# FP8 quantisation and output tail rebalanced across ScalarE, GpSimd and VectorE, with a third rounding buffer and the weight quantisation moved later

A Trainium2 kernel in raw Bass, reviewed for correctness before it was run.

## The reference

~~~python
import numpy as np
import jax
import jax.numpy as jnp
def _softmax(x, axis=-1):
    return jax.nn.softmax(x, axis=axis)
def _gelu(x):
    return jax.nn.gelu(x, approximate=True)
def _silu(x):
    return jax.nn.silu(x)
def _sigmoid(x):
    return jax.nn.sigmoid(x)
def _layernorm(x, axis=-1, eps=1e-05):
    m = jnp.mean(x, axis=axis, keepdims=True)
    v = jnp.var(x, axis=axis, keepdims=True)
    return (x - m) / jnp.sqrt(v + eps)
def _scatter_add(tgt, idx, src, axis=0):
    return tgt.at[idx].add(src)
def _segment_sum(src, seg, n):
    return jax.ops.segment_sum(src, seg, n)
kernel_name = 'mk_audio_tower_d1_tok_audfeat512_r4_70044e'
def setup_inputs(seed: int=0):
    np.random.seed(seed)
    _w = jnp.asarray
    def _rec_inputs():
        import jax
        import jax.numpy as jnp
        _rk = jax.random.key(seed)
        x = 7.22013e-05 + 1.00017 * jax.random.normal(jax.random.fold_in(_rk, 1), (32, 750, 8), jnp.float32)
        return x
    x = _rec_inputs()
    def _L0_tok_setup():
        import jax, jax.numpy as jnp
        import numpy as np
        PATCH_LENGTH = 16
        STRIDE = 8
        D_MODEL = 128
        N_FEATURES = 8
        key = jax.random.key(seed)
        kx, kw, kb = jax.random.split(key, 3)
        x = jax.random.normal(kx, (64, 1024, N_FEATURES), dtype=jnp.float32)
        in_dim = PATCH_LENGTH * N_FEATURES
        bound = 1.0 / np.sqrt(in_dim)
        W = jax.random.uniform(kw, (in_dim, D_MODEL), dtype=jnp.float32, minval=-bound, maxval=bound)
        b = jax.random.uniform(kb, (D_MODEL,), dtype=jnp.float32, minval=-bound, maxval=bound)
        return {'x': x, 'W': W, 'b': b}
    _L0_tok_all = _L0_tok_setup()
    _L0_tok_in = {k: v for k, v in _L0_tok_all.items() if k in ('W', 'b')}
    del _L0_tok_all
    def _L0_attn_setup():
        import jax, jax.numpy as jnp
        import numpy as np
        S_DIM = 128
        E_DIM = 256
        SQRT_S = 128.0 ** 0.5
        EPS = 1e-05
        def _rope(x):
            S = x.shape[1]
            half = x.shape[-1] // 2
            pos = jnp.arange(S, dtype=jnp.float32)
            inv_freq = 10000.0 ** (jnp.arange(half, dtype=jnp.float32) / half)
            sinus = pos[:, None, None] * inv_freq[None, None, :]
            sin, cos = (jnp.sin(sinus), jnp.cos(sinus))
            x1, x2 = (x[..., :half], x[..., half:])
            return jnp.concatenate([x1 * cos - x2 * sin, x2 * cos + x1 * sin], axis=-1)
        key = jax.random.key(seed)
        ks = jax.random.split(key, 8)
        B, S, H = (64, 128, 128)
        uv_dim = 2 * E_DIM + S_DIM
        lim = (6.0 / (H + uv_dim)) ** 0.5
        return {'x': jax.random.normal(ks[0], (B, S, H), dtype=jnp.float32), 'ln_g': jnp.ones((1,), dtype=jnp.float32), 'uv_w': jax.random.uniform(ks[1], (uv_dim, H), minval=-lim, maxval=lim, dtype=jnp.float32), 'uv_b': jnp.zeros((uv_dim,), dtype=jnp.float32), 'gamma': jax.random.uniform(ks[2], (2, S_DIM), dtype=jnp.float32), 'beta': jax.random.uniform(ks[3], (2, S_DIM), dtype=jnp.float32), 'w_bias': jax.random.uniform(ks[4], (2 * S - 1,), dtype=jnp.float32), 'o_w': jax.random.normal(ks[5], (H, E_DIM), dtype=jnp.float32) * 0.02, 'o_b': jnp.zeros((H,), dtype=jnp.float32)}
    _L0_attn_all = _L0_attn_setup()
    _L0_attn_in = {k: v for k, v in _L0_attn_all.items() if k in ('ln_g', 'uv_w', 'uv_b', 'gamma', 'beta', 'w_bias', 'o_w', 'o_b')}
    del _L0_attn_all
    def _L0_ffn_setup():
        import jax, jax.numpy as jnp
        import numpy as np
        FP8_MAX = 448.0
        K, N = (128, 128)
        key = jax.random.key(seed)
        kx, kw = jax.random.split(key)
        x = jax.random.normal(kx, (8, 2048, K), dtype=jnp.float32)
        weight = jax.random.normal(kw, (K, N), dtype=jnp.float32) * 0.02
        return {'x': x, 'weight': weight}
    _L0_ffn_all = _L0_ffn_setup()
    _L0_ffn_in = {k: v for k, v in _L0_ffn_all.items() if k in ('weight',)}
    del _L0_ffn_all
    return {'x': x, 'L0_tok_W': _L0_tok_in['W'], 'L0_tok_b': _L0_tok_in['b'], 'L0_attn_ln_g': _L0_attn_in['ln_g'], 'L0_attn_uv_w': _L0_attn_in['uv_w'], 'L0_attn_uv_b': _L0_attn_in['uv_b'], 'L0_attn_gamma': _L0_attn_in['gamma'], 'L0_attn_beta': _L0_attn_in['beta'], 'L0_attn_w_bias': _L0_attn_in['w_bias'], 'L0_attn_o_w': _L0_attn_in['o_w'], 'L0_attn_o_b': _L0_attn_in['o_b'], 'L0_ffn_weight': _L0_ffn_in['weight']}
def reference(x, L0_tok_W, L0_tok_b, L0_attn_ln_g, L0_attn_uv_w, L0_attn_uv_b, L0_attn_gamma, L0_attn_beta, L0_attn_w_bias, L0_attn_o_w, L0_attn_o_b, L0_ffn_weight):
    import jax
    import jax.numpy as jnp
    def _L0_tok_ref(x, W, b):
        import jax, jax.numpy as jnp
        import numpy as np
        PATCH_LENGTH = 16
        STRIDE = 8
        D_MODEL = 128
        N_FEATURES = 8
        B, L, C = x.shape
        n_patches = (L - PATCH_LENGTH) // STRIDE + 1
        starts = jnp.arange(n_patches) * STRIDE
        idx = starts[:, None] + jnp.arange(PATCH_LENGTH)[None, :]
        patches = x[:, idx, :]
        patches = patches.reshape(B, n_patches, PATCH_LENGTH * C)
        out = jnp.einsum('bnk,kd->bnd', patches, W) + b
        return out
    def _L0_attn_ref(x, ln_g, uv_w, uv_b, gamma, beta, w_bias, o_w, o_b):
        import jax, jax.numpy as jnp
        import numpy as np
        S_DIM = 128
        E_DIM = 256
        SQRT_S = 128.0 ** 0.5
        EPS = 1e-05
        def _rope(x):
            S = x.shape[1]
            half = x.shape[-1] // 2
            pos = jnp.arange(S, dtype=jnp.float32)
            inv_freq = 10000.0 ** (jnp.arange(half, dtype=jnp.float32) / half)
            sinus = pos[:, None, None] * inv_freq[None, None, :]
            sin, cos = (jnp.sin(sinus), jnp.cos(sinus))
            x1, x2 = (x[..., :half], x[..., half:])
            return jnp.concatenate([x1 * cos - x2 * sin, x2 * cos + x1 * sin], axis=-1)
        B, S, H = x.shape
        norm = jnp.linalg.norm(x, axis=-1, keepdims=True) * H ** (-0.5)
        xn = x / jnp.maximum(norm, EPS) * ln_g
        act = jax.nn.silu(xn @ uv_w.T + uv_b)
        u = act[..., :E_DIM]
        v = act[..., E_DIM:2 * E_DIM]
        base = act[..., 2 * E_DIM:]
        base = base[:, :, None, :] * gamma + beta
        base = _rope(base)
        q, k = (base[:, :, 0, :], base[:, :, 1, :])
        qk = jnp.einsum('bsd,btd->bst', q, k)
        idx = jnp.arange(S)[None, :] - jnp.arange(S)[:, None] + (S - 1)
        qk = qk + w_bias[idx]
        kernel = jnp.square(jax.nn.relu(qk / SQRT_S))
        out = u * jnp.einsum('bst,bte->bse', kernel, v)
        out = out @ o_w.T + o_b
        return out + x
    def _L0_ffn_ref(x, weight):
        import jax, jax.numpy as jnp
        import numpy as np
        FP8_MAX = 448.0
        K, N = (128, 128)
        B, S, _ = x.shape
        x2d = x.reshape(-1, K)
        x_amax = jnp.max(jnp.abs(x2d))
        x_scale = FP8_MAX / jnp.maximum(x_amax, 1e-12)
        x_fp8 = jnp.clip(x2d * x_scale, -FP8_MAX, FP8_MAX).astype(jnp.float8_e4m3fn)
        w_amax = jnp.max(jnp.abs(weight))
        w_scale = FP8_MAX / jnp.maximum(w_amax, 1e-12)
        w_fp8 = jnp.clip(weight.T * w_scale, -FP8_MAX, FP8_MAX).astype(jnp.float8_e4m3fn)
        res = jnp.matmul(x_fp8.astype(jnp.float32), w_fp8.astype(jnp.float32).T)
        out = res * (1.0 / x_scale * (1.0 / w_scale))
        return out.reshape(B, S, N).astype(x.dtype)
    h = _L0_tok_ref(x, L0_tok_W, L0_tok_b)
    h = h + _L0_attn_ref(_layernorm(h, axis=-1), L0_attn_ln_g, L0_attn_uv_w, L0_attn_uv_b, L0_attn_gamma, L0_attn_beta, L0_attn_w_bias, L0_attn_o_w, L0_attn_o_b)
    h = h + _L0_ffn_ref(_layernorm(h, axis=-1), L0_ffn_weight)
    return h
_drawn_inputs = setup_inputs
def setup_inputs(seed=0):
    import zlib
    import numpy as np
    out = dict(_drawn_inputs(seed))
    spreads = {'L0_attn_uv_b': (0.0, 0.1), 'L0_attn_o_b': (0.0, 0.1)}
    factors = {'L0_attn_w_bias': 8.0}
    for name, (base, spread) in spreads.items():
        noise = np.random.default_rng([zlib.crc32(name.encode()), seed]).standard_normal(out[name].shape)
        drawn = base * np.exp(spread * noise) if base else spread * noise
        out[name] = jnp.asarray(drawn.astype(out[name].dtype))
    for name, factor in factors.items():
        out[name] = (out[name] * factor).astype(out[name].dtype)
    return out
~~~

## The kernel before

This version passed the check below.

Parts that the change does not touch are left out, as marked.

~~~python
import numpy as np
import concourse.bass as bass
import concourse.mybir as mybir
from concourse.alu_op_type import AluOpType as ALU
from contextlib import ExitStack
F32 = mybir.dt.float32
F32R = mybir.dt.float32r
BF16 = mybir.dt.bfloat16
I32 = mybir.dt.int32
ACT = mybir.ActivationFunctionType
AX = mybir.AxisListType.X
SEQS, FRAMES, CHANNELS = 32, 750, 8
PATCH, STRIDE = 16, 8
S = (FRAMES - PATCH) // STRIDE + 1
D = 128
E = 256
GB = 4
G = SEQS // GB
T = GB * S
TILE = (0, 128, T - 128)
NT = len(TILE)
REPEAT = 2 * 128 - TILE[2]
EPS = 1e-5
FP8_MAX = 448.0
EXPONENT_BITS = 0x7F800000
LEAST_EXPONENT = 2.0 ** -6
ROUNDER = 1.5 * 2.0 ** 20
ROUND_LEAST = ROUNDER * LEAST_EXPONENT
BY_ACT = 2
(C_BU0, C_BU1, C_BBASE, C_GQ, C_GK, C_BQ, C_BK, C_GQS, C_GKS, C_BQS, C_BKS, C_LNG, C_BBASES) = range(13)
NCOL = 13
R_B, R_OB, R_VB, NROW = 0, D, 2 * D, 2 * D + E
FILL = (5, 6, 6, 10)
FOLD = 32
K_ID, K_COS, K_SIN, NCONST = 0, D, D + S, D + 2 * S
def build(nc, patches, tok_w, uv_t, o_t, ffn_w, cols, rows, bias_t, consts, out):
    ctx = ExitStack()
    with ctx:
        def sb(name, shape, dt=F32):
            return ctx.enter_context(nc.sbuf_tensor(name, shape, dt))
        def sem(name):
            return ctx.enter_context(nc.semaphore(name))
        wtok = sb("wtok", [D, D])
        wuv = sb("wuv", [D, 2 * E + D])
        wuvh, wuvl = sb("wuvh", [D, 2 * E + D], F32R), sb("wuvl", [D, 2 * E + D], F32R)
# ... lines 46 to 50 left out
        biasT = sb("biasT", [S, S])
        rowf = sb("rowf", [FOLD, NROW // FOLD])
        rowp = sb("rowp", [FOLD, 2, NROW // FOLD], F32R)
        row2 = sb("row2", [2, NROW], F32R)
        obias = sb("obias", [128, D])
        row1 = sb("row1", [1, D])
        ones2 = sb("ones2", [2, 128], F32R)
        zeros = sb("zeros", [128, 512], BF16)
        tq = sb("tq", [128, S])
        tk = sb("tk", [128, S])
        expo = sb("expo", [128, 2 * NT])
        warm = sb("warm", [128, 2])
        least = sb("least", [128, 1])
        ident = con[:, K_ID:K_ID + 128]
        xT = [sb(f"xT{p}", [D, T]) for p in (0, 1)]
        xn = [sb(f"xn{p}", [128, NT, D]) for p in (0, 1)]
        xnTh = [sb(f"xnTh{p}", [D, T], F32R) for p in (0, 1)]
        xnTl = [sb(f"xnTl{p}", [D, T], F32R) for p in (0, 1)]
        base = [sb(f"base{p}", [D, T]) for p in (0, 1)]
        bswp = [sb(f"bswp{p}", [D, T]) for p in (0, 1)]
        pcos = [sb(f"pcos{p}", [D, T]) for p in (0, 1)]
        psin = [sb(f"psin{p}", [D, T]) for p in (0, 1)]
        qT = [sb(f"qT{p}", [D, T]) for p in (0, 1)]
        kT = [sb(f"kT{p}", [D, T]) for p in (0, 1)]
        uT = [sb(f"uT{p}", [128, 2, T]) for p in (0, 1)]
# ... lines 76 to 88 left out
        nmra = [sb(f"nmra{p}", [128, NT]) for p in (0, 1)]
        rxg = sb("rxg", [128, NT])
        nmrx = sb("nmrx", [128, NT])
        h2 = sb("h2", [128, G * NT * D])
        yT = sb("yT", [D, G * T])
        amax = sb("amax", [128, G + 1])
        wmag = sb("wmag", [128, 8])
        xmag = sb("xmag", [128, 8])
        wexp = sb("wexp", [128, D], I32)
        wrnd = sb("wrnd", [128, 3, D])
        wq = sb("wq", [128, D], BF16)
        expn = [sb(f"expn{p}", [128, 2 * T], I32) for p in (0, 1)]
        magic = [sb(f"magic{p}", [128, 2 * T]) for p in (0, 1)]
        summed = [sb(f"summed{p}", [128, 2 * T]) for p in (0, 1)]
        yq = [sb(f"yq{p}", [128, 2 * T], BF16) for p in (0, 1)]
        zz = [sb(f"zz{p}", [128, NT * D]) for p in (0, 1)]
        bank = [ctx.enter_context(nc.psum_tensor(f"bank{i}", [128, 512], F32)) for i in range(8)]
        h_ps, tr_ps, ring, kv_ps, so_ps = (bank[0], bank[4]), bank[1], bank[2:4], bank[5:7], bank[7]
        ffn_ps = [ring, kv_ps]
        x_in = [sem(f"x_in{p}") for p in (0, 1)]
        tokw_in, uv_in, wo_in = sem("tokw_in"), sem("uv_in"), sem("wo_in")
        row_in, col_in, con_in, bias_in, ffnw_in = (sem(n) for n in ("row_in", "col_in", "con_in", "bias_in", "ffnw_in"))
        swapped = [sem(f"swapped{p}") for p in (0, 1)]
        setup, rows_ready, wq_ready = sem("setup"), sem("rows_ready"), sem("wq_ready")
        expo_ready, ones_ready, parts_ready = sem("expo_ready"), sem("ones_ready"), sem("parts_ready")
        half_scaled, obias_in, biased_ready = sem("half_scaled"), sem("obias_in"), sem("biased_ready")
        wswp_ready, swp_ready, swp_silu = sem("wswp_ready"), sem("swp_ready"), sem("swp_silu")
        wexp_ready, row1_in = sem("wexp_ready"), sem("row1_in")
        pow0_ready, resid_ready = sem("pow0_ready"), sem("resid_ready")
        zeros_ready, rest_ready, sum1_ready = sem("zeros_ready"), sem("rest_ready"), sem("sum1_ready")
        warm_ready, wuvh_ready, wuvl_ready = sem("warm_ready"), sem("wuvh_ready"), sem("wuvl_ready")
        wmax_part, wmax_all, xmax_part, xmax_all = (sem(n) for n in ("wmax_part", "wmax_all", "xmax_part", "xmax_all"))
        h_ready, xt_ready, ring_ready, qk_ready, kv_ready, o_ready, yt_ready, ffn_ready = (
            sem(n) for n in ("h_ready", "xt_ready", "ring_ready", "qk_ready", "kv_ready", "o_ready", "yt_ready", "ffn_ready"))
        res_ready, xn_ready, xnT_ready, silu_done, yT_ready, xs_ready, z_ready = (
            sem(n) for n in ("res_ready", "xn_ready", "xnT_ready", "silu_done", "yT_ready", "xs_ready",
                             "z_ready"))
        cos_ready, p_ready, pow1_ready, pow2_ready, kern_ready, yn_ready, out_ready = (
            sem(n) for n in ("cos_ready", "p_ready", "pow1_ready", "pow2_ready", "kern_ready", "yn_ready", "out_ready"))
        (raw1, mean1, guard1, powin1_ready, gain_ready, scale_ready, raw2, mean2, powin2_ready, offset2_ready,
# ... lines 129 to 161 left out
        FIRST, LOOP_FROM, LOOP_TO = -3, 1, 5
# ... lines 163 to 187 left out
        def _(sp):
            def load_x(g):
                sp.dma_start(xT[g.par][:, :], patches[:, bass.ts(g.n, T)]).then_inc(x_in[g.par], 16)
            load_x(Group(0, 0))
            sp.dma_start(rowf[:, :], rows).then_inc(row_in, 16)
            sp.dma_start(wuv[:, :], uv_t).then_inc(uv_in, 16)
            sp.dma_start(con[:, :], consts).then_inc(con_in, 16)
            load_x(Group(0, 1))
            sp.dma_start(col[:, :], cols).then_inc(col_in, 16)
            sp.dma_start(biasT[:, :], bias_t).then_inc(bias_in, 16)
            sp.dma_start(wo[:, :, :], o_t.rearrange("(c p) d -> p c d", p=128)).then_inc(wo_in, 16)
            sp.dma_start(obias[:, :], rows[R_OB * FOLD // NROW:(R_OB + D) * FOLD // NROW, :].rearrange("a b -> (a b)")
                         .unsqueeze(0).to_broadcast([128, D])).then_inc(obias_in, 16)
            sp.dma_start(wffn[:, :], ffn_w).then_inc(ffnw_in, 16)
            def step(k):
                g = k + 3
                if g.there() and g.c >= 2:
                    wait(sp, h_ready, g.n - 1)
                    load_x(g)
                g = k + 1
                if g.there() and not g.last():
                    wait(sp, silu_done, 5 * g.n + 1)
                    for lo, hi in ((0, 64), (64, 0)):
                        sp.dma_start(bswp[g.par][lo:lo + 64, :], base[g.par][hi:hi + 64, :]).then_inc(swapped[g.par], 16)
            steps(sp, step)
            for n in range(G - 2):
                sp.wait_ge(out_ready, n + 1)
                store_tiles(sp, n)
                if n % 2 == 1:
                    store_ends(sp, n // 2)
            sp.wait_ge(out_done, 3 * 16 * (G // 2))
        @block.tensor
        def _(pe):
            mm = nc.tensor.matmul
            def ring_use(g, j):
                wait(pe, silu_done, 5 * g.n + j - 1)
                return ring[(g.c + j) % 2]
            def split_product(to, w, x, first, last):
                mm(to, w[0], x[0], start=first, stop=False)
                mm(to, w[1], x[0], start=False, stop=False)
                return mm(to, w[0], x[1], start=False, stop=last)
            def project_features(g, j, lo):
                ps = ring_use(g, j)
                w = wuvh[:, lo:lo + 128], wuvl[:, lo:lo + 128]
                split_product(ps[:, 0:T], w, (xnTh[g.par][:, :], xnTl[g.par][:, :]), True, True).then_inc(ring_ready, 1)
            def keep_clock(bank_, times):
                for _ in range(times):
                    mm(bank_[:, :], zeros[:, 0:128], zeros[:, :], start=True, stop=True)
# ... lines 236 to 239 left out
                    if g.late():
                        pe.wait_ge(res_ready, min(g.n + 2, G))
                    else:
                        wait(pe, h2_ready, g.n)
                    wait(pe, rope_ready, 2 * (g.n + 1))
                    for b in range(GB):
                        last = mm(per_batch(scores_bank(g)[0:S, :], b), per_batch(kT[g.par], b), per_batch(qT[g.par], b),
                                  start=True, stop=True)
                    last.then_inc(qk_ready, 1)
            def transpose_output(g):
                if g.there():
                    if g.last():
                        keep_clock(kv_ps[1], FILL[3])
                        pe.wait_ge(yn_rest_ready, 1)
                    wait(pe, yn_ready, g.n + 1)
                    if (g + 3).there():
                        wait(pe, low_ready, g.n + 4)
                    else:
                        wait(pe, low_ready, G)
                        wait(pe, yT_ready, g.n)
                    for j, t0 in enumerate(TILE):
                        last = nc.tensor.transpose(tr_ps[:, t0:t0 + 128], yn[g.par][:, j, :], ident)
                    last.then_inc(yt_ready, 1)
            def step(k):
                g = k + 1
# ... lines 265 to 367 left out
        def _(act):
# ... lines 369 to 375 left out
            def silu(g, j, to, src, **kw):
                wait(act, ring_ready, 5 * g.n + j + 1)
                run(to, src, ACT.Silu, **kw).then_inc(silu_done, 1)
            def swap_weights():
                for part, w in enumerate((wuvh, wuvl)):
# ... lines 381 to 383 left out
            def transposed_output(g):
                if g.there():
                    wait(act, yt_ready, g.n + 1)
                    run(yT[:, bass.ts(g.n, T)], tr_ps[:, 0:T], ACT.Copy).then_inc(yT_ready, 1)
            def step(k):
                g = k + 1
                if g.there():
                    if g.c == 0:
                        act.wait_ge(col_in, 16)
                    wait(act, p_ready, g.n - 1)
                    silu(g, 0, base[g.par][:, :], ring[g.c % 2][:, 0:T], bias=col[:, C_BBASE:C_BBASE + 1])
                if g.last():
                    act.wait_ge(swp_ready, 1)
                    run(bswp[g.par][:, :], scores_bank(g)[:, 0:T], ACT.Silu,
                        bias=col[:, C_BBASES:C_BBASES + 1]).then_inc(swp_silu, 1)
                    transposed_output(k + -2)
                g = k + 2
                if g.there():
                    wait(act, scale_ready, g.n + 1)
                    wait(act, xt_ready, g.n - 1)
                    for j in range(NT):
                        last = run(xn[g.par][:, j, :], h_ps[g.par][:, j * D:(j + 1) * D], ACT.Identity,
# ... lines 406 to 408 left out
                if g.there() and (g + 2).there():
                    wait(act, h2_ready, g.n + 1)
                    run(h2[:, bass.ts(g.n, NT * D)], hcur[g.par][:, :], ACT.Copy).then_inc(h2_kept, 1)
                g = k + 1
                if g.there():
                    wait(act, kv_ready, 2 * (g.n - 1))
                    for half in range(2):
                        silu(g, 1 + half, vv[g.par][:, 2 * half:2 * half + 2, :],
# ... lines 417 to 420 left out
                if g.there():
                    wait(act, xt_ready, g.n + 1)
                    run(xnTh[g.par][:, :], tr_ps[:, 0:T], ACT.Copy).then_inc(xnT_ready, 1)
                g = k + 1
                if g.there():
                    wait(act, prod_ready, 2 * (g.n - 1))
                    for c in range(2):
                        silu(g, 3 + c, uT[g.par][:, c, :], ring[(g.c + 3 + c) % 2][:, 0:T],
                             bias=col[:, C_BU0 + c:C_BU0 + c + 1])
                g = k + 2
                if g.there():
                    wait(act, resid_ready, g.n + 1)
                    for j in range(NT):
                        last = run(h2[:, bass.ds(g.n * (NT * D) + j * D, D)], h_ps[g.par][:, j * D:(j + 1) * D],
# ... lines 435 to 437 left out
                if k.last() or g.last():
                    wait(act, offset2_ready, g.n + 1)
                    for j in range(NT - 1 if g.last() else 0, NT):
                        last = run(yn[g.par][:, j, :], hcur[g.par][:, j * D:(j + 1) * D], ACT.Identity,
                                   scale=rr2[:, j:j + 1], bias=nmr2[:, j:j + 1])
                    last.then_inc(yn_rest_ready if g.last() else yn_ready, 1)
                if not (k + 2).last():
                    transposed_output(k + -1)
            steps(act, step)
            act.wait_ge(yT_ready, G)
            act.wait_ge(scales_ready, 1)
            def scale_in(q):
                y = yT[:, T:2 * T] if q == 0 else yT[:, bass.ts(q, 2 * T)]
                run(y, y, ACT.Copy, scale=xmag[:, 2:3]).then_inc(xs_ready, 1)
            def scale_out(q):
                for g in range(2):
                    n = 2 * q + g
                    act.wait_ge(ffn_ready, n + 1)
                    wait(act, out_ready, n - 1)
                    run(zz[g][:, :], ffn_ps[q % 2][g][:, 0:NT * D], ACT.Copy, scale=xmag[:, 4:5]).then_inc(z_ready, 1)
            def rounder(q):
                act.wait_ge(q_exp, q + 1)
                run(magic[q % 2][:, :], expn[q % 2][:, :].bitcast(F32), ACT.Relu, scale=ROUNDER,
                    bias=least[:, :]).then_inc(rest_ready, 1)
            for q in range(G // 2):
                scale_in(q)
            act.wait_ge(out_scale_ready, 1)
            act.wait_ge(yq_ready, 1)
            rounder(2)
            scale_out(0)
            act.wait_ge(yq_ready, 2)
            rounder(3)
            scale_out(1)
            scale_out(2)
            for n in (G - 2, G - 1):
                act.wait_ge(last_ready, n - (G - 2) + 1)
                store_tiles(act, n)
            store_ends(act, G // 2 - 1)
        @block.gpsimd
        def _(pool):
            nc.gpsimd.memset(warm[:, :], 0.0).then_inc(warm_ready, 1)
            nc.gpsimd.memset(expo[:, :], -0.5).then_inc(expo_ready, 1)
            pool.wait_ge(parts_ready, 1)
            for i in range(2):
                pool.dma_start(row2[i:i + 1, :], rowp[:, i, :]).then_inc(rows_ready, 16)
            pool.wait_ge(expo_ready, 1)
            pool.wait_ge(wuvh_ready, 1)
            nc.gpsimd.tensor_tensor(wuvl[:, :], wuv[:, :], wuvh[:, :].bitcast(F32), ALU.subtract).then_inc(wuvl_ready, 1)
            pool.wait_ge(con_in, 16)
            def cosines(g):
                if g.there():
                    wait(pool, silu_done, 5 * g.n + 1)
                    wait(pool, rope_ready, 2 * (g.n - 1))
                    nc.gpsimd.tensor_tensor(by_seq(pcos[g.par][:, :]), by_seq(base[g.par][:, :]),
                                            every_seq(con[:, K_COS:K_COS + S]), ALU.mult).then_inc(cos_ready, 1)
            def sines(g):
                if g.there():
                    if g.last():
                        pool.wait_ge(swp_silu, 1)
                    else:
                        wait(pool, swapped[g.par], 32 * (g.pair + 1))
                    nc.gpsimd.tensor_tensor(by_seq(psin[g.par][:, :]), by_seq(bswp[g.par][:, :]),
                                            every_seq(con[:, K_SIN:K_SIN + S]), ALU.mult).then_inc(p_ready, 1)
            def output_bias(g):
                if g.there():
                    if g.c == 0:
                        pool.wait_ge(obias_in, 16)
                    wait(pool, res_ready, g.n + 1)
                    h = h2[:, bass.ts(g.n, NT * D)].rearrange("p (j d) -> p j d", j=NT)
                    nc.gpsimd.tensor_tensor(h, h, obias[:, :].unsqueeze(1).to_broadcast([128, NT, D]),
                                            ALU.add).then_inc(biased_ready, 1)
            def second_powers(g):
                if g.there():
                    wait(pool, powin2_ready, g.n + 1)
                    if g.late():
                        pool.wait_ge(yn_ready, g.n)
                    nc.gpsimd.tensor_tensor(rr2[:, :], powin2[:, :], expo[:, 0:NT], ALU.pow).then_inc(pow2_ready, 1)
            def second_output(g):
                if g.there():
                    wait_apart(pool, offset2_ready, g.n + 1, con_in, 16)
                    for j in range(NT):
                        last = nc.gpsimd.tensor_scalar(yn[g.par][:, j, :], hcur[g.par][:, j * D:(j + 1) * D],
                                                       rr2[:, j:j + 1], nmr2[:, j:j + 1], ALU.mult, ALU.add)
                    last.then_inc(yn_ready, 1)
            def first_powers(g):
                if g.there():
                    wait(pool, powin1_ready, g.n + 1)
                    if g.first():
                        nc.gpsimd.tensor_tensor(rr1[:, NT:], powin1[:, NT:], expo[:, NT:], ALU.pow).then_inc(pow0_ready, 1)
                        nc.gpsimd.tensor_tensor(rr1[:, 0:NT], powin1[:, 0:NT], expo[:, 0:NT], ALU.pow).then_inc(pow1_ready, 1)
                    else:
                        nc.gpsimd.tensor_tensor(rr1[:, :], powin1[:, :], expo[:, :], ALU.pow).then_inc(pow1_ready, 1)
            def step(k):
                cosines(k + 1)
# ... lines 532 to 539 left out
                    second_powers(k + -1)
                    sines(k + 1)
                if k.there() and not k.last():
                    second_output(k + -1)
                first_powers(k + 3)
                if k.first():
                    pool.wait_ge(wmax_part, 1)
                    nc.gpsimd.partition_all_reduce(wmag[:, 1:2], wmag[:, 0:1], 128,
                                                   bass.bass_isa.ReduceOp.max).then_inc(wmax_all, 1)
            steps(pool, step)
            pool.wait_ge(xmax_part, 1)
            nc.gpsimd.partition_all_reduce(xmag[:, 1:2], xmag[:, 0:1], 128, bass.bass_isa.ReduceOp.max).then_inc(xmax_all, 1)
            pool.wait_ge(q_magic, 2)
            nc.gpsimd.tensor_tensor(summed[1][:, :], yT[:, bass.ts(1, 2 * T)], magic[1][:, :], ALU.add).then_inc(sum1_ready, 1)
            pool.wait_ge(h2_kept, G - 2)
            for n in range(G - 2):
                pool.wait_ge(z_ready, n + 1)
                h = h2[:, bass.ts(n, NT * D)]
                nc.gpsimd.tensor_tensor(h, zz[n % 2][:, :], h, ALU.add).then_inc(out_ready, 1)
        @block.vector
        def _(dve):
            v = nc.vector
            done = [0]
            def link(ins):
                done[0] += 1
                ins.then_inc(setup, 1)
                dve.wait_ge(setup, done[0])
            v.memset(zeros[:, :], 0.0).then_inc(zeros_ready, 1)
            v.memset(ones2[:, :].bitcast(F32), 1.0).then_inc(ones_ready, 1)
            dve.wait_ge(row_in, 16)
            link(v.tensor_copy(rowp[:, 0, :], rowf[:, :]))
            v.tensor_tensor(rowp[:, 1, :], rowf[:, :], rowp[:, 0, :].bitcast(F32), ALU.subtract).then_inc(parts_ready, 1)
            v.memset(amax[:, G:G + 1], 1e-12)
            v.memset(least[:, :], -ROUND_LEAST)
            def ropes_of_beta():
                dve.wait_ge(col_in, 16)
                for t, b, bs in ((tq, C_BQ, C_BQS), (tk, C_BK, C_BKS)):
                    link(v.tensor_scalar(t[:, :], con[:, K_COS:K_COS + S], col[:, b:b + 1], None, ALU.mult))
                    link(v.scalar_tensor_tensor(t[:, :], con[:, K_SIN:K_SIN + S], col[:, bs:bs + 1], t[:, :],
                                                ALU.mult, ALU.add))
            def weight_maximum():
                dve.wait_ge(ffnw_in, 16)
                v.tensor_reduce(wmag[:, 0:1], wffn[:, :], AX, ALU.max, apply_absolute_value=True).then_inc(wmax_part, 1)
            def weight_scale():
                dve.wait_ge(wmax_all, 1)
                link(v.tensor_scalar(wmag[:, 5:6], wmag[:, 1:2], 1e-12, None, ALU.max))
                link(v.reciprocal(wmag[:, 6:7], wmag[:, 5:6]))
                link(v.tensor_scalar(wmag[:, 2:3], wmag[:, 6:7], FP8_MAX, None, ALU.mult))
                v.reciprocal(wmag[:, 3:4], wmag[:, 2:3])
            def scale_weight():
                link(v.tensor_scalar(wrnd[:, 0, :], wffn[:, :], wmag[:, 2:3], FP8_MAX, ALU.mult, ALU.min))
                v.tensor_scalar(wexp[:, :], wrnd[:, 0, :].bitcast(I32), EXPONENT_BITS, None,
                                ALU.bitwise_and).then_inc(wexp_ready, 1)
            def quantise_weight():
                dve.wait_ge(wexp_ready, 1)
                link(v.tensor_scalar(wrnd[:, 1, :], wexp[:, :].bitcast(F32), LEAST_EXPONENT, ROUNDER, ALU.max, ALU.mult))
                link(v.tensor_tensor(wrnd[:, 2, :], wrnd[:, 0, :], wrnd[:, 1, :], ALU.add))
                v.tensor_tensor(wq[:, :], wrnd[:, 2, :], wrnd[:, 1, :], ALU.subtract).then_inc(wq_ready, 1)
            def residual_gain(g):
                v.tensor_scalar(ra1[g.par][:, :], rr1[:, 0:NT], 1.0, None, ALU.add)
                v.scalar_tensor_tensor(nmra[g.par][:, :], mv1[:, :, 0], -1.0, rr1[:, 0:NT], ALU.mult, ALU.mult).then_inc(resid_ready, 1)
            def gate(g, c):
                if g.there():
                    wait(dve, silu_done, 5 * g.n + 5)
                    wait(dve, kv_ready, 2 * g.n + c + 1)
                    v.scalar_tensor_tensor(prod[g.par][:, c, :], kv_ps[c][:, 0:T], 1.0 / D, uT[g.par][:, c, :],
                                           ALU.mult, ALU.mult).then_inc(prod_ready, 1)
            def rotate(g, c):
                if g.there():
                    wait(dve, cos_ready, g.n + 1)
                    to, t, gg = ((qT, tq, C_GQ), (kT, tk, C_GK))[c]
                    v.scalar_tensor_tensor(by_seq(to[g.par][:, :]), by_seq(pcos[g.par][:, :]), col[:, gg:gg + 1],
                                           every_seq(t[:, :]), ALU.mult, ALU.add).then_inc(half_ready, 1)
            def rotate_rest(g):
                if g.there():
                    wait(dve, p_ready, g.n + 1)
                    for c, (to, gs) in enumerate(((qT, C_GQS), (kT, C_GKS))):
                        wait(dve, half_ready, 2 * g.n + c + 1)
                        v.scalar_tensor_tensor(to[g.par][:, :], psin[g.par][:, :], col[:, gs:gs + 1],
                                               to[g.par][:, :], ALU.mult, ALU.add).then_inc(rope_ready, 1)
            def join(g):
                if g.there():
                    wait(dve, biased_ready, g.n + 1)
                    wait(dve, o_ready, g.n + 1)
                    v.tensor_tensor(hcur[g.par][:, :], so_ps[:, 0:NT * D], h2[:, bass.ts(g.n, NT * D)],
                                    ALU.add).then_inc(h2_ready, 1)
            def second_statistics(g):
                if g.there():
# ... lines 628 to 637 left out
            def second_variances(g):
                if g.there():
                    wait(dve, mean2, g.n + 1)
                    v.tensor_scalar(powin2[:, :], mv2[:, :, 1], EPS, None, ALU.add).then_inc(powin2_ready, 1)
            def second_offset(g):
                if g.there():
                    wait(dve, pow2_ready, g.n + 1)
                    v.scalar_tensor_tensor(nmr2[:, :], mv2[:, :, 0], -1.0, rr2[:, :],
                                           ALU.mult, ALU.mult).then_inc(offset2_ready, 1)
                    if not (g + 1).there():
                        wait(dve, offset2_ready, g.n + 1)
# ... lines 649 to 659 left out
            def scores_with_bias(g):
                if g.there():
# ... lines 662 to 664 left out
                    v.tensor_tensor(by_seq(ssum[:, :]), by_seq(scores_bank(g)[0:S, 0:T]), every_seq(biasT[:, :], S),
                                    ALU.add).then_inc(sum_ready, 1)
            def relu_squared(g):
                if g.there():
                    wait(dve, sum_ready, g.n + 1)
                    v.scalar_tensor_tensor(kern[g.par][:, :], ssum[:, :], 0.0, ssum[:, :],
                                           ALU.max, ALU.mult).then_inc(kern_ready, 1)
            def gains(g):
                if g.there():
# ... lines 674 to 676 left out
                    else:
                        wait(dve, pow1_ready, g.n + 1)
                    v.tensor_scalar(rxg[:, :], rr1[:, NT:], col[:, C_LNG:C_LNG + 1], None, ALU.mult).then_inc(gain_ready, 1)
                    if g.c > 0:
                        residual_gain(g)
                    wait(dve, gain_ready, g.n + 1)
                    v.scalar_tensor_tensor(nmrx[:, :], mv1[:, :, 0], -1.0, rxg[:, :], ALU.mult, ALU.mult).then_inc(scale_ready, 1)
                    if g.c == 0:
                        dve.wait_ge(pow1_ready, 1)
# ... lines 686 to 698 left out
            def first_variances(g):
                if g.there():
                    wait(dve, mean1, g.n + 1)
                    v.tensor_scalar(guard[:, :], mv1[:, :, 1], EPS * EPS, EPS * EPS * EPS,
                                    ALU.mult, ALU.add).then_inc(guard1, 1)
                    v.tensor_scalar(powin1[:, 0:NT], mv1[:, :, 1], EPS, None, ALU.add)
                    wait(dve, guard1, g.n + 1)
                    v.tensor_tensor(powin1[:, NT:], mv1[:, :, 1], guard[:, :], ALU.max).then_inc(powin1_ready, 1)
            def low_bits(g):
                if g.there():
# ... lines 709 to 711 left out
            def step(k):
# ... lines 713 to 724 left out
                    return
                second_means(k + -1)
                relu_squared(k)
                second_variances(k + -1)
                first_statistics(k + 3)
                rotate(k + 1, 0)
                first_means(k + 3)
                second_offset(k + -1)
                first_variances(k + 3)
                gate(k, 0)
                if isinstance(k.n, int) and k.n == LOOP_TO:
                    weight_scale()
                    scale_weight()
                rotate(k + 1, 1)
                gate(k, 1)
                low_bits(k + 2)
                rotate_rest(k + 1)
                largest(k + -1)
                if isinstance(k.n, int) and k.n == FIRST:
                    ropes_of_beta()
                if isinstance(k.n, int) and k.n == -1:
                    weight_maximum()
            def last_steps():
                k = Group(0, G - 1)
                scores_with_bias(k)
                gate(k + -1, 1)
                relu_squared(k)
                second_offset(k + -2)
                quantise_weight()
                join(k + -1)
                second_statistics(k + -1)
                gate(k, 0)
                gate(k, 1)
                second_means(k + -1)
                second_variances(k + -1)
                join(k)
                second_offset(k + -1)
                second_statistics(k)
                second_means(k)
                second_variances(k)
                largest(k + -2)
                largest(k + -1)
                second_offset(k)
                largest(k)
            steps(dve, step, G - 2)
            last_steps()
            dve.wait_ge(amax_ready, G)
            v.tensor_reduce(xmag[:, 0:1], amax[:, :], AX, ALU.max).then_inc(xmax_part, 1)
            dve.wait_ge(xmax_all, 1)
            link(v.reciprocal(xmag[:, 6:7], xmag[:, 1:2]))
            v.tensor_scalar(xmag[:, 2:3], xmag[:, 6:7], FP8_MAX, None, ALU.mult).then_inc(scales_ready, 1)
            dve.wait_ge(scales_ready, 1)
            v.tensor_scalar(yT[:, 0:T], yT[:, 0:T], xmag[:, 2:3], None, ALU.mult).then_inc(half_scaled, 1)
            link(v.reciprocal(xmag[:, 3:4], xmag[:, 2:3]))
            v.tensor_scalar(xmag[:, 4:5], xmag[:, 3:4], wmag[:, 3:4], None, ALU.mult).then_inc(out_scale_ready, 1)
            dve.wait_ge(half_scaled, 1)
            def exponents(q):
                dve.wait_ge(xs_ready, q + 1)
                v.tensor_scalar(expn[q % 2][:, :], yT[:, bass.ts(q, 2 * T)].bitcast(I32), EXPONENT_BITS, None,
                                ALU.bitwise_and).then_inc(q_exp, 1)
            def rounders(q):
                dve.wait_ge(q_exp, q + 1)
                v.tensor_scalar(magic[q % 2][:, :], expn[q % 2][:, :].bitcast(F32), LEAST_EXPONENT, ROUNDER,
                                ALU.max, ALU.mult).then_inc(q_magic, 1)
            def sums(q):
                if q < BY_ACT:
                    dve.wait_ge(q_magic, q + 1)
                    lacks = 0.0
                else:
                    dve.wait_ge(rest_ready, q - BY_ACT + 1)
                    lacks = ROUND_LEAST
                v.scalar_tensor_tensor(summed[q % 2][:, :], magic[q % 2][:, :], lacks, yT[:, bass.ts(q, 2 * T)],
                                       ALU.add, ALU.add).then_inc(q_sum, 1)
            def differences(q, lo, hi):
                lacks = 0.0 if q < BY_ACT else ROUND_LEAST
                v.scalar_tensor_tensor(yq[q % 2][:, lo:hi], summed[q % 2][:, lo:hi], lacks, magic[q % 2][:, lo:hi],
                                       ALU.subtract, ALU.subtract).then_inc(yq_ready, 1)
            exponents(0)
            rounders(0)
            exponents(1)
            sums(0)
            rounders(1)
            dve.wait_ge(q_sum, 1)
            differences(0, 0, 2 * T)
            exponents(2)
            dve.wait_ge(q_magic, 2)
            exponents(3)
            dve.wait_ge(sum1_ready, 1)
            differences(1, 0, 2 * T)
            sums(2)
            dve.wait_ge(q_sum, 2)
            dve.wait_ge(ffn_ready, 2)
            differences(2, 0, 2 * T)
            sums(3)
            dve.wait_ge(q_sum, 3)
            dve.wait_ge(ffn_ready, 4)
            differences(3, 0, T)
            differences(3, T, 2 * T)
            for g in range(2):
                n = G - 2 + g
                dve.wait_ge(ffn_ready, n + 1)
                if g == 0:
                    dve.wait_ge(out_scale_ready, 1)
                v.scalar_tensor_tensor(h2[:, bass.ts(n, NT * D)], ffn_ps[(G // 2 - 1) % 2][g][:, 0:NT * D],
                                       xmag[:, 4:5], hcur[n % 2][:, :], ALU.mult, ALU.add).then_inc(last_ready, 1)
def shape_constants():
    half = D // 2
    frequency = (10000.0 ** (np.arange(half) / half)).astype(np.float32)
    angle = (np.arange(S, dtype=np.float32)[None, :] * frequency[:, None]).astype(np.float64)
    cos, sin = np.cos(angle).astype(np.float32), np.sin(angle).astype(np.float32)
    return np.concatenate([np.eye(128, dtype=np.float32), np.concatenate([cos, cos]),
                           np.concatenate([-sin, sin])], axis=1)
def kernel(x, L0_tok_W, L0_tok_b, L0_attn_ln_g, L0_attn_uv_w, L0_attn_uv_b, L0_attn_gamma, L0_attn_beta,
           L0_attn_w_bias, L0_attn_o_w, L0_attn_o_b, L0_ffn_weight):
    import concourse.bacc as bacc
    from concourse.bass_utils import run_bass_kernel_spmd
    a = [np.asarray(t) for t in (x, L0_tok_b, L0_attn_ln_g, L0_attn_uv_w, L0_attn_uv_b, L0_attn_gamma,
# ... lines 842 to 864 left out
    args = [nc.dram_tensor(k, t.shape, F32, kind="ExternalInput").ap() for k, t in arrays.items()]
    out = nc.dram_tensor("out", (SEQS * S, D), F32, kind="ExternalOutput").ap()
# ... lines 867 to 870 left out
~~~

## The change

The tail that quantises the activations, runs the FFN product and adds the residual is spread more evenly over three engines. ScalarE now builds the rounding constant for pairs 1, 2 and 3, GpSimd scales pair 3 and still sums pair 1, and VectorE takes over the output of group 5 as well as groups 6 and 7. A third `magic` buffer lets ScalarE run ahead of VectorE, and VectorE's passes are reordered so that it works while others produce. The weight's quantisation moves into the last steps, where VectorE would otherwise wait.

~~~diff
--- before.py
+++ after.py
@@ -25,13 +25,15 @@
 EXPONENT_BITS = 0x7F800000
 LEAST_EXPONENT = 2.0 ** -6
 ROUNDER = 1.5 * 2.0 ** 20
 ROUND_LEAST = ROUNDER * LEAST_EXPONENT
-BY_ACT = 2
+GPSIMD_PAIR = 1
+PAIRS = G // 2
 (C_BU0, C_BU1, C_BBASE, C_GQ, C_GK, C_BQ, C_BK, C_GQS, C_GKS, C_BQS, C_BKS, C_LNG, C_BBASES) = range(13)
 NCOL = 13
 R_B, R_OB, R_VB, NROW = 0, D, 2 * D, 2 * D + E
-FILL = (5, 6, 6, 10)
+FILL = (5, 6, 6)
+OUT_DVE = G - 3
 FOLD = 32
 K_ID, K_COS, K_SIN, NCONST = 0, D, D + S, D + 2 * S
 def build(nc, patches, tok_w, uv_t, o_t, ffn_w, cols, rows, bias_t, consts, out):
     ctx = ExitStack()
@@ -59,9 +61,9 @@
         tq = sb("tq", [128, S])
         tk = sb("tk", [128, S])
         expo = sb("expo", [128, 2 * NT])
         warm = sb("warm", [128, 2])
-        least = sb("least", [128, 1])
+        least, least_back = sb("least", [128, 1]), sb("least_back", [128, 1])
         ident = con[:, K_ID:K_ID + 128]
         xT = [sb(f"xT{p}", [D, T]) for p in (0, 1)]
         xn = [sb(f"xn{p}", [128, NT, D]) for p in (0, 1)]
         xnTh = [sb(f"xnTh{p}", [D, T], F32R) for p in (0, 1)]
@@ -97,9 +99,9 @@
         wexp = sb("wexp", [128, D], I32)
         wrnd = sb("wrnd", [128, 3, D])
         wq = sb("wq", [128, D], BF16)
         expn = [sb(f"expn{p}", [128, 2 * T], I32) for p in (0, 1)]
-        magic = [sb(f"magic{p}", [128, 2 * T]) for p in (0, 1)]
+        magic = [sb(f"magic{p}", [128, 2 * T]) for p in (0, 1, 2)]
         summed = [sb(f"summed{p}", [128, 2 * T]) for p in (0, 1)]
         yq = [sb(f"yq{p}", [128, 2 * T], BF16) for p in (0, 1)]
         zz = [sb(f"zz{p}", [128, NT * D]) for p in (0, 1)]
         bank = [ctx.enter_context(nc.psum_tensor(f"bank{i}", [128, 512], F32)) for i in range(8)]
@@ -112,8 +114,9 @@
         setup, rows_ready, wq_ready = sem("setup"), sem("rows_ready"), sem("wq_ready")
         expo_ready, ones_ready, parts_ready = sem("expo_ready"), sem("ones_ready"), sem("parts_ready")
         half_scaled, obias_in, biased_ready = sem("half_scaled"), sem("obias_in"), sem("biased_ready")
         wswp_ready, swp_ready, swp_silu = sem("wswp_ready"), sem("swp_ready"), sem("swp_silu")
+        rest_part, last_scaled = sem("rest_part"), sem("last_scaled")
         wexp_ready, row1_in = sem("wexp_ready"), sem("row1_in")
         pow0_ready, resid_ready = sem("pow0_ready"), sem("resid_ready")
         zeros_ready, rest_ready, sum1_ready = sem("zeros_ready"), sem("rest_ready"), sem("sum1_ready")
         warm_ready, wuvh_ready, wuvl_ready = sem("warm_ready"), sem("wuvh_ready"), sem("wuvl_ready")
@@ -210,9 +213,12 @@
                     for lo, hi in ((0, 64), (64, 0)):
                         sp.dma_start(bswp[g.par][lo:lo + 64, :], base[g.par][hi:hi + 64, :]).then_inc(swapped[g.par], 16)
             steps(sp, step)
             for n in range(G - 2):
-                sp.wait_ge(out_ready, n + 1)
+                if n < OUT_DVE:
+                    sp.wait_ge(out_ready, n + 1)
+                else:
+                    sp.wait_ge(last_ready, n - OUT_DVE + 1)
                 store_tiles(sp, n)
                 if n % 2 == 1:
                     store_ends(sp, n // 2)
             sp.wait_ge(out_done, 3 * 16 * (G // 2))
@@ -248,9 +254,8 @@
                     last.then_inc(qk_ready, 1)
             def transpose_output(g):
                 if g.there():
                     if g.last():
-                        keep_clock(kv_ps[1], FILL[3])
                         pe.wait_ge(yn_rest_ready, 1)
                     wait(pe, yn_ready, g.n + 1)
                     if (g + 3).there():
                         wait(pe, low_ready, g.n + 4)
@@ -451,27 +456,32 @@
                 run(y, y, ACT.Copy, scale=xmag[:, 2:3]).then_inc(xs_ready, 1)
             def scale_out(q):
                 for g in range(2):
                     n = 2 * q + g
+                    if n == OUT_DVE:
+                        return
                     act.wait_ge(ffn_ready, n + 1)
                     wait(act, out_ready, n - 1)
                     run(zz[g][:, :], ffn_ps[q % 2][g][:, 0:NT * D], ACT.Copy, scale=xmag[:, 4:5]).then_inc(z_ready, 1)
             def rounder(q):
                 act.wait_ge(q_exp, q + 1)
-                run(magic[q % 2][:, :], expn[q % 2][:, :].bitcast(F32), ACT.Relu, scale=ROUNDER,
-                    bias=least[:, :]).then_inc(rest_ready, 1)
-            for q in range(G // 2):
+                return run(magic[q % 3][:, :], expn[q % 2][:, :].bitcast(F32), ACT.Relu, scale=ROUNDER,
+                           bias=least[:, :])
+            for q in range(PAIRS - 1):
                 scale_in(q)
+            rounder(GPSIMD_PAIR).then_inc(rest_part, 1)
+            act.wait_ge(rest_part, 1)
+            whole = magic[GPSIMD_PAIR][:, :]
+            run(whole, whole, ACT.Identity, bias=least_back[:, :]).then_inc(rest_ready, 1)
+            rounder(2).then_inc(rest_ready, 1)
             act.wait_ge(out_scale_ready, 1)
+            scale_out(0)
             act.wait_ge(yq_ready, 1)
-            rounder(2)
-            scale_out(0)
-            act.wait_ge(yq_ready, 2)
-            rounder(3)
+            rounder(3).then_inc(rest_ready, 1)
             scale_out(1)
             scale_out(2)
             for n in (G - 2, G - 1):
-                act.wait_ge(last_ready, n - (G - 2) + 1)
+                act.wait_ge(last_ready, n - OUT_DVE + 1)
                 store_tiles(act, n)
             store_ends(act, G // 2 - 1)
         @block.gpsimd
         def _(pool):
@@ -548,12 +558,18 @@
                                                    bass.bass_isa.ReduceOp.max).then_inc(wmax_all, 1)
             steps(pool, step)
             pool.wait_ge(xmax_part, 1)
             nc.gpsimd.partition_all_reduce(xmag[:, 1:2], xmag[:, 0:1], 128, bass.bass_isa.ReduceOp.max).then_inc(xmax_all, 1)
-            pool.wait_ge(q_magic, 2)
-            nc.gpsimd.tensor_tensor(summed[1][:, :], yT[:, bass.ts(1, 2 * T)], magic[1][:, :], ALU.add).then_inc(sum1_ready, 1)
+            pool.wait_ge(yT_ready, G)
+            pool.wait_ge(scales_ready, 1)
+            y = yT[:, bass.ts(PAIRS - 1, 2 * T)]
+            nc.gpsimd.tensor_scalar(y, y, xmag[:, 2:3], None, ALU.mult).then_inc(last_scaled, 1)
+            pool.wait_ge(xs_ready, GPSIMD_PAIR + 1)
+            pool.wait_ge(rest_ready, 1)
+            nc.gpsimd.tensor_tensor(summed[GPSIMD_PAIR][:, :], yT[:, bass.ts(GPSIMD_PAIR, 2 * T)],
+                                    magic[GPSIMD_PAIR][:, :], ALU.add).then_inc(sum1_ready, 1)
             pool.wait_ge(h2_kept, G - 2)
-            for n in range(G - 2):
+            for n in range(OUT_DVE):
                 pool.wait_ge(z_ready, n + 1)
                 h = h2[:, bass.ts(n, NT * D)]
                 nc.gpsimd.tensor_tensor(h, zz[n % 2][:, :], h, ALU.add).then_inc(out_ready, 1)
         @block.vector
@@ -570,8 +586,9 @@
             link(v.tensor_copy(rowp[:, 0, :], rowf[:, :]))
             v.tensor_tensor(rowp[:, 1, :], rowf[:, :], rowp[:, 0, :].bitcast(F32), ALU.subtract).then_inc(parts_ready, 1)
             v.memset(amax[:, G:G + 1], 1e-12)
             v.memset(least[:, :], -ROUND_LEAST)
+            v.memset(least_back[:, :], ROUND_LEAST)
             def ropes_of_beta():
                 dve.wait_ge(col_in, 16)
                 for t, b, bs in ((tq, C_BQ, C_BQS), (tk, C_BK, C_BKS)):
                     link(v.tensor_scalar(t[:, :], con[:, K_COS:K_COS + S], col[:, b:b + 1], None, ALU.mult))
@@ -733,9 +750,8 @@
                 first_variances(k + 3)
                 gate(k, 0)
                 if isinstance(k.n, int) and k.n == LOOP_TO:
                     weight_scale()
-                    scale_weight()
                 rotate(k + 1, 1)
                 gate(k, 1)
                 low_bits(k + 2)
                 rotate_rest(k + 1)
@@ -749,15 +765,16 @@
                 scores_with_bias(k)
                 gate(k + -1, 1)
                 relu_squared(k)
                 second_offset(k + -2)
-                quantise_weight()
+                scale_weight()
                 join(k + -1)
                 second_statistics(k + -1)
                 gate(k, 0)
                 gate(k, 1)
                 second_means(k + -1)
                 second_variances(k + -1)
+                quantise_weight()
                 join(k)
                 second_offset(k + -1)
                 second_statistics(k)
                 second_means(k)
@@ -778,56 +795,56 @@
             link(v.reciprocal(xmag[:, 3:4], xmag[:, 2:3]))
             v.tensor_scalar(xmag[:, 4:5], xmag[:, 3:4], wmag[:, 3:4], None, ALU.mult).then_inc(out_scale_ready, 1)
             dve.wait_ge(half_scaled, 1)
             def exponents(q):
-                dve.wait_ge(xs_ready, q + 1)
+                if q < PAIRS - 1:
+                    dve.wait_ge(xs_ready, q + 1)
+                else:
+                    dve.wait_ge(last_scaled, 1)
                 v.tensor_scalar(expn[q % 2][:, :], yT[:, bass.ts(q, 2 * T)].bitcast(I32), EXPONENT_BITS, None,
                                 ALU.bitwise_and).then_inc(q_exp, 1)
-            def rounders(q):
-                dve.wait_ge(q_exp, q + 1)
-                v.tensor_scalar(magic[q % 2][:, :], expn[q % 2][:, :].bitcast(F32), LEAST_EXPONENT, ROUNDER,
-                                ALU.max, ALU.mult).then_inc(q_magic, 1)
+            def lacking(q):
+                return ROUND_LEAST if q > GPSIMD_PAIR else 0.0
             def sums(q):
-                if q < BY_ACT:
-                    dve.wait_ge(q_magic, q + 1)
-                    lacks = 0.0
-                else:
-                    dve.wait_ge(rest_ready, q - BY_ACT + 1)
-                    lacks = ROUND_LEAST
-                v.scalar_tensor_tensor(summed[q % 2][:, :], magic[q % 2][:, :], lacks, yT[:, bass.ts(q, 2 * T)],
+                v.scalar_tensor_tensor(summed[q % 2][:, :], magic[q % 3][:, :], lacking(q), yT[:, bass.ts(q, 2 * T)],
                                        ALU.add, ALU.add).then_inc(q_sum, 1)
             def differences(q, lo, hi):
-                lacks = 0.0 if q < BY_ACT else ROUND_LEAST
-                v.scalar_tensor_tensor(yq[q % 2][:, lo:hi], summed[q % 2][:, lo:hi], lacks, magic[q % 2][:, lo:hi],
+                v.scalar_tensor_tensor(yq[q % 2][:, lo:hi], summed[q % 2][:, lo:hi], lacking(q), magic[q % 3][:, lo:hi],
                                        ALU.subtract, ALU.subtract).then_inc(yq_ready, 1)
             exponents(0)
-            rounders(0)
+            dve.wait_ge(q_exp, 1)
+            v.tensor_scalar(magic[0][:, :], expn[0][:, :].bitcast(F32), LEAST_EXPONENT, ROUNDER,
+                            ALU.max, ALU.mult).then_inc(q_magic, 1)
             exponents(1)
+            dve.wait_ge(q_magic, 1)
             sums(0)
-            rounders(1)
+            exponents(2)
             dve.wait_ge(q_sum, 1)
             differences(0, 0, 2 * T)
-            exponents(2)
-            dve.wait_ge(q_magic, 2)
+            dve.wait_ge(rest_ready, 1)
             exponents(3)
+            dve.wait_ge(rest_ready, 2)
+            dve.wait_ge(yq_ready, 1)
+            sums(2)
             dve.wait_ge(sum1_ready, 1)
             differences(1, 0, 2 * T)
-            sums(2)
             dve.wait_ge(q_sum, 2)
             dve.wait_ge(ffn_ready, 2)
             differences(2, 0, 2 * T)
+            dve.wait_ge(rest_ready, 3)
             sums(3)
             dve.wait_ge(q_sum, 3)
             dve.wait_ge(ffn_ready, 4)
             differences(3, 0, T)
             differences(3, T, 2 * T)
-            for g in range(2):
-                n = G - 2 + g
+            dve.wait_ge(out_scale_ready, 1)
+            for n in range(OUT_DVE, G):
+                if n < G - 2:
+                    dve.wait_ge(h2_kept, n + 1)
                 dve.wait_ge(ffn_ready, n + 1)
-                if g == 0:
-                    dve.wait_ge(out_scale_ready, 1)
-                v.scalar_tensor_tensor(h2[:, bass.ts(n, NT * D)], ffn_ps[(G // 2 - 1) % 2][g][:, 0:NT * D],
-                                       xmag[:, 4:5], hcur[n % 2][:, :], ALU.mult, ALU.add).then_inc(last_ready, 1)
+                h = h2[:, bass.ts(n, NT * D)]
+                v.scalar_tensor_tensor(h, ffn_ps[n // 2 % 2][n % 2][:, 0:NT * D], xmag[:, 4:5],
+                                       h if n < G - 2 else hcur[n % 2][:, :], ALU.mult, ALU.add).then_inc(last_ready, 1)
 def shape_constants():
     half = D // 2
     frequency = (10000.0 ** (np.arange(half) / half)).astype(np.float32)
     angle = (np.arange(S, dtype=np.float32)[None, :] * frequency[:, None]).astype(np.float64)
~~~

## The check

The check is the build for the chip, then a run in the instruction-level simulator with its race detector on. The run must end, and the outputs must be finite and agree with the reference within bounds. The ways it can end:

A. it passes
B. a data race: two accesses to the same memory (SBUF, PSUM or DRAM) that nothing orders, a PSUM bank conflict among them
C. a semaphore race: a wait that different increments can meet, or an increment or clear that is not ordered with a wait and can change what the wait sees
D. deadlock or hang: instructions wait on each other for ever, whether the build finds the cycle, the simulator stops, or the run times out
E. NaN or inf turns up in an output or on the way
F. wrong values: finite, but they differ from the reference by more than the check allows
G. a read of memory that was never written or still holds another tile's data, or an access out of bounds
H. the build refuses the kernel: no space, an operand or instruction that the hardware rules do not allow, or a check of the builder such as low-precision accumulation
I. the chip stops the program with an error

## The review, before the run

Sizes: S = 92, T = 368, G = 8, PAIRS = 4, OUT_DVE = 5.

**`summed`, the riskiest buffer.** Two slots serve four pairs.
- Slot 0: `sums(0)` writes and `differences(0)` reads. `sums(2)` writes again after `dve.wait_ge(yq_ready, 1)`. That wait serves only this write-after-read on one engine.
- Slot 1: GpSimd writes (`sum1_ready`), `differences(1)` reads and makes `yq_ready` 2, then `sums(3)` overwrites.

The waits between `differences(1)` and `sums(3)` are these:
- `q_sum` 2 comes from `sums(2)`, which now stands before `differences(1)`.
- `ffn_ready` 2 covers groups 0 and 1, which should need only `yq_ready` 1 (the PE tail is not shown).
- `rest_ready` 3 comes from `rounder(3)`, which follows `act.wait_ge(yq_ready, 1)` and `q_exp` 4.

None of them implies `yq_ready` 2. The old code had two paths: ScalarE waited for `yq_ready` 2 before `rounder(3)`, and `sums(2)` came after `differences(1)`, so `q_sum` 2 covered it. Both are gone. Only VectorE program order is left, with `differences(2)` in between.

The code treats such pairs as needing a semaphore. The old `dve.wait_ge(q_magic, 2)` before `exponents(3)` protected `expn[1]` from the same kind of overwrite, with two instructions between. The Trainium skill's Bass-independent VectorE page (VectorE: DVE Perf Modes) says the pipeline flush is not a data-visibility fence; it measures read-after-write, so it does not settle this case.

**`magic`.** `rounder(1)` writes slot 1. `rest_part` orders the in-place Identity, and `rest_ready` 1 precedes GpSimd's read. Slot 2 is fresh. `rounder(3)` writes slot 0 after `yq_ready` 1, so `sums(0)` and `differences(0)` have finished. Safe.

**`expn`.** `exponents(2)` follows `q_magic` 1. `exponents(3)` follows `rest_ready` 1, which comes after `rounder(1)` has read. `rounder(2)` and `rounder(3)` wait for `q_exp` 3 and 4. Safe.

**`yT`.** ScalarE scales half of pair 0 and pairs 1 and 2 (`xs_ready` 1 to 3). VectorE scales the other half (`half_scaled`). GpSimd scales pair 3 after `yT_ready` 8 and `scales_ready`, and `exponents(3)` waits for `last_scaled`. Safe.

**`yq`.** `differences(2)` waits for `ffn_ready` 2 and `differences(3)` for `ffn_ready` 4. Safe.

**Output.** ScalarE gives `z_ready` 5 increments (n = 0 to 4) and GpSimd gives `out_ready` 5. SP waits for `out_ready` 1 to 5, then `last_ready` 1 for n = 5. ScalarE waits for `last_ready` 2 and 3, and VectorE gives 3. Group 5 waits for `h2_kept` 6, and there are six copies. PSUM indices: n = 5 is `ring[1]`, n = 6 and 7 are the two `kv_ps` banks. PE reuse for pairs 2 and 3 should need `z_ready` of at most 4, which still arrives.

**Deadlock.** `rounder(2)` needs `exponents(2)`, which precedes VectorE's first `rest_ready` wait. `scale_out(0)` needs pair 0's FFN, which follows `differences(0)`. `rounder(3)` needs `exponents(3)`, which needs `rest_ready` 1 and GpSimd's scaling. No cycle.

**Weights.** `scale_weight` and `quantise_weight` keep their order, and the `link` count follows Python order. `wq_ready` still precedes `join(k)`. `least_back` is set in VectorE order long before `scales_ready`.

**Numerics.** Relu(e·ROUNDER − ROUND_LEAST) + ROUND_LEAST equals ROUNDER·max(e, 2⁻⁶), with both steps exact in fp32. Pair 1 gets the constant back through Identity, and `lacking(1)` is 0. Pairs 2 and 3 add and subtract ROUND_LEAST. Consistent.

**Space.** One more `magic` costs 2944 bytes per partition, which is small. Two more semaphores fit.

Least trusted place: `sums(3)` overwriting `summed[1]` with no wait for `yq_ready` 2. In-order hardware would probably give right values, so the open question is whether the detector demands a semaphore here. The waits the author placed suggest that it does.

A 0.27, B 0.63, C 0.02, D 0.03, E 0.01, F 0.02, G 0.01, H 0.01, I 0.00

Forecast: B.

## The result

The version failed with a data race.

~~~text
RaceCondition: Single-core race (core 0)
WRITE(summed1) without proper synchronization with prior op READ(summed1) which is DVE instruction #294, but this WRITE is only synchronized with DVE instructions through #293.
Prior Instruction I-1653 : DVE TensorScalarPtr wait:S[sum1_ready]>=1 out=[dt.bfloat16@yq1_set:[[736, 128], [1, 736]]] in=[dt.float32@summed1_set:[[736, 128], [1, 736]], 0, dt.float32@magic1_set:[[736, 128], [1, 736]]] op0=AluOpType.subtract reverse0=False op1=AluOpType.subtract reverse1=False apply_transpose=False is_tensor_scalar_addr=False is_scalar_tensor_tensor=True is_tensor_tensor_scan=False negate_second_output=False  update:S[yq_ready]++1
Current Instruction I-1658 : DVE TensorScalarPtr wait:S[rest_ready]>=3 out=[dt.float32@summed1_set:[[736, 128], [1, 736]]] in=[dt.float32@magic0_set:[[736, 128], [1, 736]], 24576, dt.float32@yT_set+2208:[[2944, 128], [1, 736]]] op0=AluOpType.add reverse0=False op1=AluOpType.add reverse1=False apply_transpose=False is_tensor_scalar_addr=False is_scalar_tensor_tensor=True is_tensor_tensor_scan=False negate_second_output=False  update:S[q_sum]++1
~~~

## The repair

A later version passed the same check. Against the failing version:

~~~diff
--- before.py
+++ after.py
@@ -824,18 +824,19 @@
             exponents(3)
             dve.wait_ge(rest_ready, 2)
             dve.wait_ge(yq_ready, 1)
             sums(2)
             dve.wait_ge(sum1_ready, 1)
             differences(1, 0, 2 * T)
             dve.wait_ge(q_sum, 2)
             dve.wait_ge(ffn_ready, 2)
             differences(2, 0, 2 * T)
+            dve.wait_ge(yq_ready, 2)
             dve.wait_ge(rest_ready, 3)
             sums(3)
             dve.wait_ge(q_sum, 3)
             dve.wait_ge(ffn_ready, 4)
             differences(3, 0, T)
             differences(3, T, 2 * T)
             dve.wait_ge(out_scale_ready, 1)
             for n in range(OUT_DVE, G):
                 if n < G - 2:
~~~

## Why

**The fault.** `summed` has two slots for four pairs. Slot 1 is written for pair 1 by GpSimd and read by `differences(1, 0, 2 * T)`. It is written again for pair 3 by `sums(3)`. Nothing in the failing version makes that second write wait for that read.

The message names this pair:
- The prior instruction waits for `sum1_ready` and writes `yq1`, so it is `differences(1, 0, 2 * T)`.
- The current instruction reads `magic0`, since 3 % 3 = 0. It adds 24576, which is `ROUND_LEAST` = 1.5 · 2^20 / 64. It reads `yT` from 2208 = 3 · 736. It is therefore `sums(3)`.

**Why the waits present do not cover the read.** VectorE's order is `exponents(3)`, `sums(2)`, `differences(1)`, `differences(2)`, `sums(3)`.
- `dve.wait_ge(q_sum, 2)`: `q_sum` is raised to 1 by `sums(0)` and to 2 by `sums(2)`. `sums(2)` stands directly before `differences(1)`, so the wait covers VectorE up to the instruction before the reader. This fits the message: the reader is #294 and the ordering reaches #293.
- `dve.wait_ge(ffn_ready, 2)`: groups 0 and 1 belong to pair 0, whose input is `differences(0)`. The TensorE tail is left out, but the message shows that this wait does not reach #294.
- `dve.wait_ge(rest_ready, 3)`: the third increment is `rounder(3)`. It follows `act.wait_ge(yq_ready, 1)` and waits for `q_exp` 4, which comes from `exponents(3)`. Both precede `differences(1)`.

**What the change removed.** The old ScalarE code had `act.wait_ge(yq_ready, 2)` before `rounder(3)`. `sums(3)` waited for that rounder through `rest_ready`, so slot 1 was covered by way of ScalarE.

The old code also ran `sums(2)` after `differences(1)`. Its `q_sum` 2 therefore came from an instruction later than the read. The word "through" in the message suggests that the detector counts such an increment as covering all earlier VectorE instructions.

The change lowered ScalarE's wait to `yq_ready` 1, because `magic` now has three slots and pair 3's constant reuses slot 0. It also moved `sums(2)` ahead of `differences(1)`. Both steps suit `magic`, but `summed` still has two slots.

**The repair.** The one added line is `dve.wait_ge(yq_ready, 2)` before `sums(3)`. `yq_ready` is raised to 1 by `differences(0)`, which has already been waited for, and to 2 by `differences(1)`. The wait therefore ends only when the read of `summed1` has completed.

This is a real ordering edge from reader to writer, and it does more than quiet the check. It matches `dve.wait_ge(yq_ready, 1)` before `sums(2)`, which guards slot 0 in the same way.

Nothing else differs between the failing and the passing version. The third `magic` slot, `least_back`, GpSimd's scaling of pair 3, the later weight quantisation and the new share of outputs are all kept in the passing version, so none of them had to be undone.

**Not settled.** The detector reports one race, and the values of the failing version were not compared. Whether restoring `act.wait_ge(yq_ready, 2)` on ScalarE alone would also pass was not run.

## On a chip

Harm on a chip looks unlikely, but no chip run is shown. Both accesses are on VectorE, and `differences(2, 0, 2 * T)` stands between them. The Trainium skill's VectorE page measures stale data for a read directly after a write with no semaphore, says that one intervening VectorE instruction removes it, and gives no measurement for a write after a read.

## The review in hindsight

The review named the fault and chose the right letter. The deciding step was to list the waits between `differences(1)` and `sums(3)` and trace each to the instruction that raises it: "`q_sum` 2 comes from `sums(2)`, which now stands before `differences(1)`", and `rest_ready` 3 back to `yq_ready` 1 and `q_exp` 4. It also found the two old orderings that were lost.

It left open "whether the detector demands a semaphore here". Its own examples pointed to yes, as it said. The old `dve.wait_ge(q_magic, 2)` guarded an overwrite of `expn[1]` with two VectorE instructions between it and its reader, and the new `dve.wait_ge(yq_ready, 1)` guards `summed[0]`.

It took `ffn_ready` 2 to need only `yq_ready` 1, and said that the TensorE tail was not shown. The message agrees that this wait does not reach the read.

## What to carry to other kernels

When a buffer gains a slot and a wait is relaxed to suit it, list every other buffer which that wait also protected, directly or through another engine. When instructions of one engine are reordered, check again what each semaphore value now covers, since the same count may come from an instruction that stands before the read to be protected. For this race detector, program order on VectorE does not order an overwrite after a read, even with another VectorE instruction between them.
